# A change to a kernel

A Trainium2 kernel in raw Bass for eight cores. Each change is traced through the code before it is run; then its result is given, and at the end why.

## The inputs

From the reference program:

~~~python
kernel_name = 'mk_seq_postln_d1_jaxref_2048_a02b2d'
def setup_inputs(seed: int = 0):
    np.random.seed(seed)
    _w = jnp.asarray
    def _L0_attn_setup():
        import jax, jax.numpy as jnp
        import numpy as np
        B, S, D, H = (4, 2048, 2048, 16)
        DH = D // H
        key = jax.random.key(seed)
        ks = jax.random.split(key, 11)
        p = 0.02
        return {'x': jax.random.normal(ks[0], (B, S, D), jnp.float32), 'Wq': jax.random.normal(ks[1], (D, D), jnp.float32) * p, 'bq': jax.random.normal(ks[2], (D,), jnp.float32) * p, 'Wk': jax.random.normal(ks[3], (D, D), jnp.float32) * p, 'bk': jax.random.normal(ks[4], (D,), jnp.float32) * p, 'Wv': jax.random.normal(ks[5], (D, D), jnp.float32) * p, 'bv': jax.random.normal(ks[6], (D,), jnp.float32) * p, 'Wo': jax.random.normal(ks[7], (D, D), jnp.float32) * p, 'bo': jax.random.normal(ks[8], (D,), jnp.float32) * p, 'spiral_weight': jax.random.normal(ks[9], (H,), jnp.float32), 'helix_rotation': jax.random.normal(ks[10], (D,), jnp.float32)}
    _L0_attn_in = _L0_attn_setup()
    def _L0_ffn_setup():
        import jax, jax.numpy as jnp
        import numpy as np
        L, N, E, H, K = (2048, 8, 2048, 8192, 8)
        key = jax.random.key(seed)
        ks = jax.random.split(key, 6)
        return {'x': jax.random.normal(ks[0], (L, N, E), dtype=jnp.float32), 'proj1': jax.random.normal(ks[1], (H, E), dtype=jnp.float32) * 0.02, 'proj1_bias': jax.random.normal(ks[2], (H,), dtype=jnp.float32) * 0.02, 'proj2': jax.random.normal(ks[3], (E, H), dtype=jnp.float32) * 0.02, 'proj2_bias': jax.random.normal(ks[4], (E,), dtype=jnp.float32) * 0.02, 'gate_w': jax.random.normal(ks[5], (E, K), dtype=jnp.float32)}
    _L0_ffn_in = _L0_ffn_setup()
    _d = {
        "L0_attn_x": _L0_attn_in["x"],
        "L0_attn_Wq": _L0_attn_in["Wq"],
        "L0_attn_bq": _L0_attn_in["bq"],
        "L0_attn_Wk": _L0_attn_in["Wk"],
        "L0_attn_bk": _L0_attn_in["bk"],
        "L0_attn_Wv": _L0_attn_in["Wv"],
        "L0_attn_bv": _L0_attn_in["bv"],
        "L0_attn_Wo": _L0_attn_in["Wo"],
        "L0_attn_bo": _L0_attn_in["bo"],
        "L0_attn_spiral_weight": _L0_attn_in["spiral_weight"],
        "L0_attn_helix_rotation": _L0_attn_in["helix_rotation"],
        "L0_ffn_proj1": _L0_ffn_in["proj1"],
        "L0_ffn_proj1_bias": _L0_ffn_in["proj1_bias"],
        "L0_ffn_proj2": _L0_ffn_in["proj2"],
        "L0_ffn_proj2_bias": _L0_ffn_in["proj2_bias"],
        "L0_ffn_gate_w": _L0_ffn_in["gate_w"],
    }
    _x0 = _d["L0_attn_x"]
    _d["L0_attn_x"] = jax.random.normal(jax.random.fold_in(jax.random.key(seed), 1), (4, 2048, 2048), dtype=_x0.dtype)
    del _x0
    return _d
~~~

## The kernel

This version passes the check below. Parts that the changes do not touch are left out, as marked.

~~~python
import contextlib
import math
import numpy as np
import concourse.bass as bass
import concourse.mybir as mybir
from concourse.bass_utils import run_bass_kernel_spmd
F32 = mybir.dt.float32
BF16 = mybir.dt.bfloat16
AF = mybir.ActivationFunctionType
ALU = mybir.AluOpType
AX = mybir.AxisListType
PI = math.pi
RSQRT_DH = 1.0 / math.sqrt(128.0)
EPS = 1e-5
NRING = 6
G_P2 = 64
def ring(n):
    return n if n < 2 else (n - 2) % NRING
def ring_full(n):
    return 16 if n < 2 else 16 * ((n - 2) // NRING + 1)
V_SEQ = ([(0, b) for b in range(8)] + [(1, b) for b in range(8)]
         + [(0, b) for b in range(8, 16)] + [(1, b) for b in range(8, 16)]
         + [(c, b) for c in (2, 3) for b in range(16)])
V_POS = {cb: n for n, cb in enumerate(V_SEQ)}
V_JOBS = [4, 3, 3, 2, 3, 3, 3, 3, 4, 4, 4, 4, 4, 0, 0, 0]
def jobs(h):
    return 6 + V_JOBS[h] if h < 13 else 7 if h == 13 else 5 if h == 14 else 0
def job(h, j):
    if h == 13 and j == 6:
        return "k", 15, 0
    if h == 14:
        return ("k", 15, j + 1) if j < 3 else ("q", 15, j - 3)
    if j < 4:
        return "k", h + 1, j
    if j < 6:
        return "q", h + 1, j - 4
    return ("v",) + V_SEQ[20 + sum(V_JOBS[:h]) + j - 6]
def job_ends(h, j):
    if h < 13:
        return (16 * j + 15) // jobs(h)
    return (16 * j + 15) // 8 if j < 6 else 15
def begun(h, tc):
    n = jobs(h) * tc if h < 13 else 8 * tc if h == 14 or tc < 12 else 48 + 4 * tc
    return min(n, 16 * jobs(h))
JOBS = [(h, j) for h in range(16) for j in range(jobs(h))]
JOB_BANK = {job(h, j): 6 + n % 2 for n, (h, j) in enumerate(JOBS)}
def norm_step(h):
    return 13 if h in (3, 13) else 12
def turn(h, tc):
    return 18 * h - (h > 0) + tc + (h > 0 and tc > 2) + (h < 15 and tc > norm_step(h))
def build():
    nc = bass.Bass("TRN2", target_bir_lowering=False)
    xtc = nc.dram_tensor("xtc", [16, 128, 2048], F32, kind="ExternalInput").ap()
    xn = nc.dram_tensor("xn", [1024, 2048], F32, kind="ExternalInput").ap()
    wqt = nc.dram_tensor("wqt", [16, 128, 2048], F32, kind="ExternalInput").ap()
    wkt = nc.dram_tensor("wkt", [16, 128, 2048], F32, kind="ExternalInput").ap()
    wvc = nc.dram_tensor("wvc", [16, 128, 2048], F32, kind="ExternalInput").ap()
    won = nc.dram_tensor("won", [16, 128, 2048], F32, kind="ExternalInput").ap()
    p1t = nc.dram_tensor("p1t", [64, 128, 2048], F32, kind="ExternalInput").ap()
    p2n = nc.dram_tensor("p2n", [4, 16, 128, 2048], F32, kind="ExternalInput").ap()
    bvr = nc.dram_tensor("bvr", [1, 2048], F32, kind="ExternalInput").ap()
    bor = nc.dram_tensor("bor", [1, 2048], F32, kind="ExternalInput").ap()
    b2r = nc.dram_tensor("b2r", [1, 2048], F32, kind="ExternalInput").ap()
    b1b = nc.dram_tensor("b1b", [128, 64], F32, kind="ExternalInput").ap()
    consts = nc.dram_tensor("consts", [128, 68], F32, kind="ExternalInput").ap()
    xbo_scr = nc.dram_tensor("xbo_scr", [1024, 2048], F32, kind="Internal").ap()
    x1_scr = nc.dram_tensor("x1_scr", [1024, 2048], F32, kind="Internal").ap()
    r2_scr = nc.dram_tensor("r2_scr", [1024, 512], F32, kind="Internal").ap()
    out = nc.dram_tensor("out", [1024, 2048], F32, kind="ExternalOutput").ap()
    with contextlib.ExitStack() as ctx:
        def sbuf(name, shape, dt, **kw):
            return ctx.enter_context(nc.sbuf_tensor(name, shape, dt, **kw))
        def sem(name):
            return ctx.enter_context(nc.semaphore(name))
        H = sbuf("H", [128, 65536], BF16, is_transpose_dest=True)
        X = sbuf("X", [128, 16384], BF16, is_transpose_dest=True)
        W = sbuf("W", [128, NRING * 2048], BF16)
        wslab = [W[:, i * 2048:(i + 1) * 2048] for i in range(NRING)]
        b2_bc = sbuf("b2_bc", [128, 2048], F32)
        bo_bc = sbuf("bo_bc", [128, 2048], F32)
        ln_st = [sbuf(f"ln_st{i}", [128, 24 if i < 7 else 30], F32) for i in range(8)]
        ln_mv = [sbuf(f"ln_mv{i}", [128, 2], F32) for i in range(8)]
        ln_cols = sbuf("ln_cols", [128, 24], F32)
        ln_sd, ln_rs, ln_nm = [[ln_cols[:, k * 8 + i:k * 8 + i + 1] for i in range(8)]
                               for k in range(3)]
        eps_sb = sbuf("eps_sb", [128, 1], F32)
        pool_a = [H[:, 49152 + i * 1024:49152 + (i + 1) * 1024] for i in range(16)]
        kbuf2 = [X[:, i * 2048:(i + 1) * 2048] for i in range(2)]
        qbuf = [X[:, 4096 + i * 1024:5120 + i * 1024] for i in range(2)]
        pbuf = [X[:, 6144 + i * 1024:7168 + i * 1024] for i in range(3)]
        acc = X[:, 9216:11264].bitcast(F32)
        rec = X[:, 11264:13312].bitcast(F32)
        avraw = X[:, 13312:15360].bitcast(F32)
        rec15 = H[:, 28672:30720].bitcast(F32)
        avraw15 = H[:, 30720:32768].bitcast(F32)
        sq_q = X[:, 15360:16384]
        wk = [wslab[0], H[:, 63488:65536]]
        wv1 = [H[:, 55296 + i * 2048:57344 + i * 2048] for i in range(4)]
        part = [X[:, i * 1024:(i + 1) * 1024].bitcast(F32) for i in range(16)]
        hl = b2_bc[:, 0:1024].bitcast(BF16)
        bv_bc = [b2_bc[:, 1024 + i * 512:1536 + i * 512] for i in range(2)]
        wo_sb = ([H[:, 32768 + i * 2048:32768 + (i + 1) * 2048] for i in range(4)]
                 + wslab[2:6] + [H[:, 16384 + i * 2048:18432 + i * 2048] for i in range(6)]
                 + [H[:, 12288 + i * 2048:14336 + i * 2048] for i in range(2)])
        xb = [H[:, i * 4096:(i + 1) * 4096].bitcast(F32) for i in range(3)]
        x1bf = [H[:, 40960 + i * 2048:40960 + (i + 1) * 2048] for i in range(2)]
        p1_own = [H[:, 45056 + i * 2048:47104 + i * 2048] for i in range(2)]
        hid = [H[:, i * 1024:(i + 1) * 1024] for i in range(64)]
        x1ld = [bo_bc[:, i * 512:(i + 1) * 512] for i in range(4)]
# ... lines 110 to 122 left out
        cw_sb = sbuf("cw_sb", [128, 16], F32)
        sinv = sbuf("sinv", [128, 16], F32)
        cosv = sbuf("cosv", [128, 16], F32)
        qsc = sbuf("qsc", [128, 16], F32)
        bqs = sbuf("bqs", [128, 16], F32)
        bks = sbuf("bks", [128, 16], F32)
        b1_sb = sbuf("b1_sb", [128, 64], F32)
        ones_sq_sb = sbuf("ones_sq_sb", [128, 128], BF16)
        onesf_sb = sbuf("onesf_sb", [128, 128], F32)
        xpieces = sbuf("xpieces", [128, 1024], F32)
        xpiece = [xpieces[:, i * 512:(i + 1) * 512] for i in range(2)]
        kbuf = [kbuf2[i % 2] for i in range(15)] + [xpieces[:].bitcast(BF16)]
        nmax = sbuf("nmax", [128, 2], F32)
        nsel = sbuf("nsel", [128, 8], F32)
        nbc = sbuf("nbc", [128, 2], F32)
        nprod = sbuf("nprod", [128, 1], F32)
        nroot = sbuf("nroot", [128, 1], F32)
        half_sb = sbuf("half_sb", [128, 1], F32)
        warm = sbuf("warm", [128, 1], F32)
        neg_b = sbuf("neg_b", [128, 16], F32)
        ps = ctx.enter_context(nc.psum_tensor("ps", [128, 4096], F32))
        bank = [ps[:, i * 512:(i + 1) * 512] for i in range(8)]
        pair = [ps[:, 0:1024], ps[:, 1024:2048]]
        ps_av = ps[:, 2048:3072]
        s_bias, s_late = sem("s_bias"), sem("s_late")
        s_bo = sem("s_bo")
        s_bv = [sem("s_bv0"), sem("s_bv1")]
        s_b2 = sem("s_b2")
        s_xt = [sem(f"s_xt{i}") for i in range(8)]
        s_x = [sem(f"s_x{i}") for i in range(16)]
        s_xp = [sem("s_xp0"), sem("s_xp1")]
        s_xbo = [sem("s_xbo0"), sem("s_xbo1")]
        s_wk = [sem("s_wk0"), sem("s_wk1")]
        s_wq = sem("s_wq")
        s_wv = [sem(f"s_wv{i}") for i in range(4)]
        s_wv1 = [sem(f"s_wv1{i}") for i in range(4)]
        s_w = [sem(f"s_w{i}") for i in range(NRING)]
        s_own = [sem("s_own0"), sem("s_own1")]
        s_wo = [sem(f"s_wo{i}") for i in range(16)]
        s_wl = [sem(f"s_wl{i}") for i in range(4)]
        s_xb = [sem(f"s_xb{i}") for i in range(3)]
        s_x1w = [sem(f"s_x1w{i}") for i in range(3)]
        s_x1r = [sem(f"s_x1r{i}") for i in range(4)]
        s_r2w = sem("s_r2w")
        s_r2r = sem("s_r2r")
        s_out = sem("s_out")
        pe_k, pe_q, pe_v = sem("pe_k"), sem("pe_q"), sem("pe_v")
        pe_part, d_part = sem("pe_part"), sem("d_part")
        pe_nsum, pe_nall = sem("pe_nsum"), sem("pe_nall")
        pe_sc, pe_av, pe_den = sem("pe_sc"), sem("pe_av"), sem("pe_den")
        pe_wo = sem("pe_wo")
        pe_f1, pe_p2, pe_f2 = sem("pe_f1"), sem("pe_p2"), sem("pe_f2")
        pe_last = sem("pe_last")
        a_trig, a_k, a_q = sem("a_trig"), sem("a_k"), sem("a_q")
        a_ksq, a_qsq, a_exp = sem("a_ksq"), sem("a_qsq"), sem("a_exp")
        a_av, a_den = sem("a_av"), sem("a_den")
        a_sd1, a_x1 = sem("a_sd1"), sem("a_x1")
        a_gelu, a_sd2 = sem("a_gelu"), sem("a_sd2")
        a_out = sem("a_out")
        d_trig, d_const, d_v = sem("d_trig"), sem("d_const"), sem("d_v")
        d_nsel, d_nprod = sem("d_nsel"), sem("d_nprod")
        d_acc, d_hl, d_norm = sem("d_acc"), sem("d_hl"), sem("d_norm")
        d_xbo, d_r1 = sem("d_xbo"), sem("d_r1")
        d_mv1, d_x1bf = sem("d_mv1"), sem("d_x1bf")
        d_r2, d_mv2, d_nm2 = sem("d_r2"), sem("d_mv2"), sem("d_nm2")
        d_out = sem("d_out")
        g_root, g_negb = sem("g_root"), sem("g_negb")
        g_out = sem("g_out")
        def x_t(c, i):
            return H[:, c * 8192 + i * 512:c * 8192 + (i + 1) * 512]
        def v_blk(c, b):
            o = 32768 + (c % 2) * 8192 + b * 512
            return H[:, o:o + 512]
        def half(i, n=1024):
            return slice(i * n, (i + 1) * n)
        block = ctx.enter_context(nc.Block())
        @block.sync
        def _(e):
            e.dma_start(out=consts_sb[:], in_=consts[:]).then_inc(s_bias, 16)
            def load_bv(c):
                e.dma_start(out=bv_bc[c % 2],
                            in_=bvr[:, half(c, 512)].to_broadcast([128, 512]),
                            ).then_inc(s_bv[c % 2], 16)
            load_bv(0)
            load_bv(1)
            e.wait_ge(d_v, 18)
            e.dma_start(out=b1_sb[:], in_=b1b[:]).then_inc(s_late, 16)
            e.dma_start(out=bo_bc[:], in_=bor.to_broadcast([128, 2048]),
                        ).then_inc(s_bo, 16)
            for i in range(33):
                if i == 5:
# ... lines 214 to 236 left out
            e.wait_ge(d_v, 64)
            e.wait_ge(pe_den, 16)
            e.dma_start(out=b2_bc[:], in_=b2r.to_broadcast([128, 2048])).then_inc(s_b2, 16)
            x1t = X[:].rearrange("p (i c) -> p i c", c=1024)
            for s in range(8):
# ... lines 242 to 254 left out
            def x1_load(n):
                p, s = divmod(n, 8)
                e.dma_start(out=x1ld[n % 4],
                            in_=x1_scr[s * 128:(s + 1) * 128, half(p, 512)],
                            ).then_inc(s_x1r[n % 4], 16)
# ... lines 260 to 271 left out
                            ).then_inc(s_r2r, 16)
            for s in range(8):
                rows = slice(s * 128, (s + 1) * 128)
                if s < 4:
                    e.wait_ge(d_r2, 25 + s)
                    x1_load(28 + s)
                e.wait_ge(d_out, 2 * s + 1)
                e.dma_start(out=out[rows, 1536:2048], in_=r2[3][s]).then_inc(s_out, 16)
                e.wait_ge(g_out, s + 1)
                e.dma_start(out=out[rows, 1024:1536], in_=r2[2][s]).then_inc(s_out, 16)
                e.wait_ge(d_out, 2 * s + 2)
                e.dma_start(out=out[rows, 512:1024], in_=r2[1][s]).then_inc(s_out, 16)
            e.wait_ge(s_out, 512)
        @block.gpsimd
        def _(e):
            def load(dst, src, done):
                e.dma_start(out=dst, in_=src, max_dma_last_dim=8192).then_inc(done, 16)
            for g in range(4):
                load(H[:, half(g, 2048)], xtc[g], s_x[g])
                load(wslab[2 + g], wvc[g], s_wv[g])
                load(H[:, half(4 + g, 2048)], xtc[4 + g], s_x[4 + g])
                load(wv1[g], wvc[4 + g], s_wv1[g])
            load(wk[0], wkt[0], s_wk[0])
            load(wslab[1], wqt[0], s_wq)
            for i in range(8, 16):
                load(H[:, half(i, 2048)], xtc[i], s_x[i])
            load(wk[1], wkt[1], s_wk[1])
            for h in range(16):
                if h < 15:
                    if h < 14:
                        e.wait_ge(pe_k, 4 * (h + 1))
                        load(wk[h % 2], wkt[h + 2], s_wk[h % 2])
                    e.wait_ge(pe_q, 2 * (h + 1))
                    load(wslab[1], wqt[h + 1], s_wq)
                e.wait_ge(d_nprod, h + 1)
                e.tensor_tensor(nroot[:], nprod[:], half_sb[:], ALU.pow).then_inc(g_root, 1)
                e.wait_ge(g_root, h + 1)
                e.tensor_single_scalar(neg_b[:, h:h + 1], nroot[:], -1.0,
                                       ALU.mult).then_inc(g_negb, 1)
                if h == 1:
                    e.wait_ge(pe_v, 24)
                    for g in range(4):
                        load(wslab[2 + g], wvc[8 + g], s_wv[g])
                if h == 9:
                    e.wait_ge(pe_v, 48)
                    for g in range(4):
                        load(wslab[2 + g], wvc[12 + g], s_wv[g])
                if h == 12:
                    e.wait_ge(pe_av, 192)
                    for d in range(4):
                        load(wo_sb[d], won[d], s_wo[d])
                if h == 13:
                    e.wait_ge(pe_v, 64)
                    for d in range(4, 8):
                        load(wo_sb[d], won[d], s_wo[d])
                if h == 14:
                    e.wait_ge(pe_k, 64)
# ... lines 329 to 331 left out
            for d in range(14, 16):
                load(wo_sb[d], won[d], s_wo[d])
            def slab(n, src):
                load(wslab[ring(n)], src, s_w[ring(n)])
            for n in range(2):
                slab(n, p1t[n])
# ... lines 338 to 363 left out
        def _(t):
            def k_mm(h, c, i, b):
                return t.matmul(bank[b], wk[h % 2][:, half(i, 128)], x_t(c, i),
                                start=(i == 0), stop=(i == 15))
            def q_mm(c, i, b):
                return t.matmul(bank[b], wslab[1][:, half(i, 128)], x_t(c, i),
                                start=(i == 0), stop=(i == 15))
            def v_mm(c, blk, i, b, i0=0, i1=16):
                w = wv1[i // 4] if c == 1 else wslab[2 + i // 4]
                return t.matmul(bank[b], x_t(blk // 4, i)[:, half(blk % 4, 128)],
                                w[:, half(i % 4, 512)],
                                start=(i == i0), stop=(i == i1 - 1))
            def norm_sums(h, dst):
                t.wait_ge(a_ksq, 2 * (h + 1))
                t.wait_ge(a_qsq, 2 * (h + 1))
                for c in range(4):
                    t.matmul(dst[32 * c:32 * c + 32, 0:512], ones_sq_sb[:, 0:32],
                             hl[:, half(c, 512)], start=True, stop=True)
                for c in range(4):
                    ins = t.matmul(dst[32 * c:32 * c + 32, 512:768],
                                   ones_sq_sb[:, 0:32], sq_q[:, half(c, 256)],
                                   start=True, stop=True)
                ins.then_inc(pe_nsum, 1)
            def norm_all(h, dst):
                t.wait_ge(d_nsel, h + 1)
                t.matmul(dst[:, 0:8], onesf_sb[:], nsel[:], start=True,
                         stop=True).then_inc(pe_nall, 1)
            for g in range(4):
# ... lines 392 to 407 left out
            def k_job(c, b):
                for i in range(16):
                    if i % 4 == 0:
                        t.wait_ge(s_x[4 * c + i // 4], 16)
                    ins = k_mm(0, c, i, b)
                ins.then_inc(pe_k, 1)
            def q_job(c, b):
                for i in range(16):
                    ins = q_mm(c, i, b)
                ins.then_inc(pe_q, 1)
            def v_job(blk, b, i0=0, i1=16):
                for i in range(i0, i1):
                    ins = v_mm(0, blk, i, b)
                if i1 == 16:
                    ins.then_inc(pe_v, 1)
# ... lines 423 to 446 left out
            def filler(h, u):
                j, i = divmod(u, 16)
                kind, hd, c = job(h, j)
                b = JOB_BANK[job(h, j)]
                if i == 0:
# ... lines 452 to 454 left out
                    else:
# ... lines 456 to 460 left out
                        else:
                            t.wait_ge(d_v, V_POS[hd2, c2] + 1)
                if kind == "k":
                    if c == 0 and i == 0:
                        t.wait_ge(s_wk[hd % 2], 16 * (hd // 2 + 1))
                    ins = k_mm(hd, c, i, b)
                    if i == 15:
                        ins.then_inc(pe_k, 1)
                elif kind == "q":
                    if c == 0 and i == 0:
                        t.wait_ge(s_wq, 16 * (hd + 1))
                    ins = q_mm(c, i, b)
                    if i == 15:
                        ins.then_inc(pe_q, 1)
                else:
                    if hd >= 2 and c == 0 and i % 4 == 0:
                        t.wait_ge(s_wv[i // 4], 16 * hd)
                    ins = v_mm(hd, c, i, b)
                    if i == 15:
                        ins.then_inc(pe_v, 1)
            def fill(h, u0, u1):
                for u in range(u0, u1):
                    filler(h, u)
            def p_v(n):
                h, tc = divmod(n, 16)
                t.wait_ge(a_exp, n + 1)
                if tc == 0 and h > 0:
                    t.wait_ge(a_av, h)
                if h % 4 == 0 and tc in (0, 12, 13, 14, 15):
                    t.wait_ge(d_v, V_POS[h // 4, max(11, tc)] + 1)
                for sc in range(2):
                    ins = t.matmul(bank[4 + sc], v_blk(h // 4, tc)[:, half(h % 4, 128)],
                                   pbuf[n % 3][:, half(sc, 512)],
                                   start=(tc == 0), stop=(tc == 15))
                ins.then_inc(pe_av, 1)
            def denom(h, dst):
                t.wait_ge(d_hl, h + 1)
                for sc in range(2):
                    for part in range(2):
                        ins = t.matmul(dst[:, half(sc, 512)], ones_sq_sb[:],
                                       hl[:, half(2 * part + sc, 512)],
                                       start=(part == 0), stop=(part == 1))
                ins.then_inc(pe_den, 1)
            def wo_ready(d):
                t.wait_ge(s_wo[d], 16)
                t.wait_ge(d_norm, d + 1)
            def wo_mm(s, d, c):
                ins = t.matmul(bank[s * 4 + c], pool_a[d][:, half(s, 128)],
                               wo_sb[d][:, half(c, 512)], start=(d == 0), stop=(d == 15))
                if d == 15:
                    ins.then_inc(pe_wo, 1)
            def wo_fill(d):
                wo_ready(d)
                for c in (2, 3):
                    wo_mm(1, d, c)
            for h in range(16):
                t.wait_ge(a_k, 4 * (h + 1))
                t.wait_ge(a_q, 2 * (h + 1))
                for tc in range(16):
                    n = 16 * h + tc
                    k = turn(h, tc)
                    if n == 1:
                        t.wait_ge(d_nprod, 1)
                    elif tc == 3 and h > 0:
                        t.wait_ge(a_exp, n)
                    elif tc == 4 and h > 0:
                        t.wait_ge(a_den, h)
                    elif tc == norm_step(h) + 1 and h < 15:
                        t.wait_ge(a_exp, n)
# ... lines 530 to 579 left out
            for d in range(14):
                for c in (0, 1):
                    wo_mm(1, d, c)
                if d == 5:
                    t.wait_ge(a_exp, 256)
                    denom(15, pair[1])
            t.wait_ge(a_den, 16)
            for d in range(14):
                for c in (2, 3):
# ... lines 589 to 672 left out
        def _(a):
            a.wait_ge(d_trig, 1)
            a.activation(out=sinv[:], in_=w_sb[:], func=AF.Sin)
            a.drain()
            a.activation(out=cosv[:], in_=cw_sb[:], func=AF.Sin).then_inc(a_trig, 1)
            a.activation(out=warm[:], in_=eps_sb[:], func=AF.Exp)
            a.wait_ge(d_const, 1)
            def k_out(h, c):
                a.wait_ge(pe_k, 4 * h + c + 1)
                a.activation(out=kbuf[h][:, half(c, 512)], in_=k_from(h, c),
                             func=AF.Identity, scale=sinv[:, h:h + 1],
                             bias=bks[:, h:h + 1]).then_inc(a_k, 1)
            def q_out(h, c):
                a.wait_ge(pe_q, 2 * h + c + 1)
                a.activation(out=qbuf[h % 2][:, half(c, 512)], in_=q_from(h, c),
                             func=AF.Identity, scale=qsc[:, h:h + 1],
                             bias=bqs[:, h:h + 1]).then_inc(a_q, 1)
            def k_from(h, c):
                return bank[(0, 1, 6, 7)[c] if h == 0 else JOB_BANK["k", h, c]]
            def q_from(h, c):
                return bank[2 + c if h == 0 else JOB_BANK["q", h, c]]
            def k_square(h, i):
                a.wait_ge(a_k, 4 * h + 2 * i + 2)
                a.activation(out=hl[:, half(i)], in_=kbuf[h][:, half(i)],
                             func=AF.Square).then_inc(a_ksq, 1)
            def q_square(h, c0, c1):
                a.wait_ge(a_q, 2 * h + c1)
                a.activation(out=sq_q[:, c0 * 512:c1 * 512],
                             in_=qbuf[h % 2][:, c0 * 512:c1 * 512],
                             func=AF.Square).then_inc(a_qsq, c1 - c0)
            def p_v_out(h):
                a.wait_ge(pe_av, 16 * (h + 1))
                if 0 < h < 15:
                    a.wait_ge(d_norm, h)
                a.activation(out=avraw if h < 15 else avraw15, in_=ps_av, func=AF.Copy).then_inc(a_av, 1)
            def denom_out(h, src):
                a.wait_ge(pe_den, h + 1)
                a.activation(out=rec if h < 15 else rec15, in_=src, func=AF.Copy).then_inc(a_den, 1)
            a.wait_ge(d_v, 16)
            k_out(0, 0)
            k_out(0, 1)
            k_square(0, 0)
            q_out(0, 0)
            q_out(0, 1)
            q_square(0, 0, 2)
            k_out(0, 2)
            k_out(0, 3)
            k_square(0, 1)
            for h in range(16):
                for tc in range(16):
                    n = 16 * h + tc
                    if tc == 0:
                        a.wait_ge(g_negb, h + 1)
                    if n >= 3:
                        a.wait_ge(pe_av, n - 2)
                        a.wait_ge(d_acc, n - 2)
                    a.wait_ge(pe_sc, n + 1)
                    a.activation(out=pbuf[n % 3], in_=pair[turn(h, tc) % 2], func=AF.Exp,
                                 bias=neg_b[:, h:h + 1]).then_inc(a_exp, 1)
                    if tc == 0 and h > 0:
                        p_v_out(h - 1)
                    if tc == 2 and h > 0:
                        denom_out(h - 1, pair[(turn(h, 2) + 1) % 2])
                    for j in range(jobs(h)):
                        kind, hd, c = job(h, j)
                        if job_ends(h, j) == tc and kind == "k":
                            if (hd, c) == (15, 0):
                                a.wait_ge(s_xbo[0], 256)
                                a.wait_ge(s_xbo[1], 256)
                            k_out(hd, c)
                        if job_ends(h, j) == tc and kind == "q":
                            q_out(hd, c)
                    if h < 15:
# ... lines 746 to 757 left out
            for s in range(8):
                a.wait_ge(d_mv1, s + 1)
                a.activation(out=ln_sd[s][:], in_=ln_mv[s][:, 1:2], func=AF.Sqrt,
                             bias=eps_sb[:]).then_inc(a_sd1, 1)
                a.wait_ge(d_x1bf, s + 1)
                a.activation(out=xb[s % 3], in_=xb[s % 3], func=AF.Identity,
                             scale=ln_rs[s][:], bias=ln_nm[s][:]).then_inc(a_x1, 1)
            a.wait_ge(s_late, 16)
            for ho in range(64):
                a.wait_ge(pe_f1, ho + 1)
                if ho == 0:
                    a.wait_ge(s_x1w[0], 48)
                    a.wait_ge(s_x1w[1], 48)
                    a.wait_ge(s_x1w[2], 32)
                a.activation(out=hid[ho], in_=ps[:, half(ho % 4)], func=AF.Gelu,
                             bias=b1_sb[:, ho:ho + 1]).then_inc(a_gelu, 1)
            for s in range(8):
                a.wait_ge(d_mv2, s + 1)
                a.activation(out=ln_sd[s][:], in_=ln_mv[s][:, 1:2], func=AF.Sqrt,
                             bias=eps_sb[:]).then_inc(a_sd2, 1)
                a.wait_ge(d_nm2, s + 1)
                a.activation(out=r2[0][s], in_=r2[0][s], func=AF.Identity,
                             scale=ln_rs[s][:], bias=ln_nm[s][:]).then_inc(a_out, 1)
                a.wait_ge(a_out, s + 1)
# ... lines 782 to 784 left out
        def _(v):
            v.memset(eps_sb[:], EPS)
            v.memset(half_sb[:], 0.5)
            v.memset(ones_sq_sb[:], 1.0)
            v.memset(onesf_sb[:], 1.0)
            v.wait_ge(s_bias, 16)
# ... lines 791 to 812 left out
            def v_out(c, blk, b):
                v.wait_ge(pe_v, V_POS[c, blk] + 1)
                if c >= 2 and blk == 0:
                    v.wait_ge(s_bv[c % 2], 32)
                    v.wait_ge(pe_av, 64 * (c - 1))
                v.tensor_add(v_blk(c, blk), bank[b], bv_bc[c % 2]).then_inc(d_v, 1)
            def norm_pick(h, src):
                v.wait_ge(pe_nsum, h + 1)
                v.tensor_reduce(nmax[:, 0:1], src[:, 0:512], AX.X, ALU.max)
                v.tensor_reduce(nmax[:, 1:2], src[:, 512:768], AX.X, ALU.max)
                v.drain()
                v.tensor_scalar(nsel[:, 0:4], pick4_sb, nmax[:, 0:1], None, ALU.mult)
                v.tensor_scalar(nsel[:, 4:8], pick4_sb, nmax[:, 1:2], None,
                                ALU.mult).then_inc(d_nsel, 1)
            def norm_out(h, src):
                v.wait_ge(pe_nall, h + 1)
                v.tensor_reduce(nbc[:], src[:, 0:8].rearrange("p (n f) -> p n f", n=2),
                                AX.X, ALU.max)
                v.drain()
                if h > 0:
                    v.wait_ge(g_root, h)
                v.tensor_scalar(nprod[:], nbc[:, 0:1], nbc[:, 1:2], 1e-30, ALU.mult,
                                ALU.add).then_inc(d_nprod, 1)
            def recip(h, i):
                v.wait_ge(a_den, h + 1)
                r = rec if h < 15 else rec15
                v.reciprocal(r[:, half(i, 256)], r[:, half(i, 256)])
            def normalise(h):
                v.wait_ge(a_av, h + 1)
                v.drain()
                v.tensor_mul(pool_a[h], avraw if h < 15 else avraw15,
                             rec if h < 15 else rec15).then_inc(d_norm, 1)
            def add_bo(i):
                v.wait_ge(s_xp[i % 2], 16 * (i // 2 + 1))
                v.tensor_add(xpiece[i % 2], xpiece[i % 2],
                             bo_bc[:, half(i % 4, 512)]).then_inc(d_xbo, 1)
            for g in range(4):
                v.drain()
                for a in range(16):
                    c, blk = V_SEQ[a]
                    if g < 3:
                        v.wait_ge(pe_part, 16 * g + a + 1)
                    else:
                        v.wait_ge(pe_v, a + 1)
                    if g == 0 and a % 8 == 0:
                        v.wait_ge(s_bv[c], 16)
                    if g < 3:
                        v.tensor_add(part[a], bank[a % 8],
                                     bv_bc[c] if g == 0 else part[a]).then_inc(d_part, 1)
                    else:
                        v.tensor_add(v_blk(c, blk), bank[a % 8], part[a]).then_inc(d_v, 1)
            for blk in range(8, 12):
                v_out(0, blk, 4 + blk % 2)
                if blk == 10:
                    norm_pick(0, pair[1])
            norm_out(0, pair[1])
            for h in range(16):
                for tc in range(16):
                    n = 16 * h + tc
                    if tc == norm_step(h) and h < 15:
                        norm_pick(h + 1, pair[(turn(h, tc) + 1) % 2])
                    if tc == norm_step(h) + 1 and h < 15:
                        norm_out(h + 1, pair[(turn(h, tc - 1) + 1) % 2])
                    if tc == 1:
                        v.wait_ge(a_exp, n + 1)
                        v.drain()
                        v.tensor_add(acc, pbuf[(n - 1) % 3], pbuf[n % 3]).then_inc(d_acc, 2)
                    if tc > 1:
                        v.wait_ge(a_exp, n + 1)
                        v.drain()
                        v.tensor_add(acc, acc, pbuf[n % 3]).then_inc(d_acc, 1)
                    if 0 < h < 15 and 3 <= tc <= 6:
                        recip(h - 1, tc - 3)
                    if 0 < h < 15 and tc == 7:
                        normalise(h - 1)
                    if 0 < h < 12 and tc in (1, 8, 10) and (h, tc) != (11, 10):
                        if h == 1 and tc == 1:
                            v.wait_ge(s_bo, 16)
                        add_bo(3 * h - 3 + (1, 8, 10).index(tc))
                    for j in range(jobs(h)):
                        kind, c, blk = job(h, j)
                        if job_ends(h, j) == tc and kind == "v":
                            v_out(c, blk, JOB_BANK[kind, c, blk])
                    if tc == 15:
                        v.drain()
                        v.tensor_copy(hl[:, half(0)], acc)
                        v.drain()
                        v.tensor_sub(hl[:, half(1)], acc, hl[:, half(0)]).then_inc(d_hl, 1)
            for h in (14, 15):
                for i in range(4):
                    recip(h, i)
                normalise(h)
            for s in range(8):
                v.wait_ge(s_xb[s % 3], 16 * (s // 3 + 1))
                for c in range(4):
                    v.wait_ge(pe_wo, 4 * s + c + 1)
                    v.tensor_add(xb[s % 3][:, half(c, 512)], bank[(s % 2) * 4 + c],
                                 xb[s % 3][:, half(c, 512)]).then_inc(d_r1, 1)
                    v.drain()
                    v.bn_stats(ln_st[s][:, c * 6:(c + 1) * 6], xb[s % 3][:, half(c, 512)])
                v.drain()
                v.bn_aggr(ln_mv[s][:], ln_st[s][:, 0:24]).then_inc(d_mv1, 1)
                v.wait_ge(a_sd1, s + 1)
                v.reciprocal(ln_rs[s][:], ln_sd[s][:])
                v.drain()
                v.scalar_tensor_tensor(ln_nm[s][:], ln_mv[s][:, 0:1], -1.0, ln_rs[s][:],
                                       ALU.mult, ALU.mult)
                v.drain()
# ... lines 921 to 925 left out
            def add_b2(n):
                v.wait_ge(s_x1r[n % 4], 16 * (n // 4 + 1))
                v.tensor_add(x1ld[n % 4], x1ld[n % 4], b2_bc[:, half(n // 8, 512)])
            for p in range(4):
                r_p = r2a if p == 0 else r2[p]
                for s in range(8):
# ... lines 932 to 935 left out
                        v.drain()
                    elif s >= 4 and p < 3:
                        add_b2(n)
                        v.drain()
                    if p == 3 and s == 5:
                        v.wait_ge(pe_p2, 56)
                        v.tensor_add(r_p[7], bank[7], x1ld[3])
                    if p == 3 and s == 7:
                        for hf in range(2):
                            cs = half(hf, 256)
                            v.wait_ge(pe_last, hf + 1)
                            v.tensor_add(r_p[7][:, cs], bank[hf][:, 0:256], r_p[7][:, cs])
                            v.drain()
                            v.bn_stats(ln_st[7][:, 18 + hf * 6:24 + hf * 6], r_p[7][:, cs])
                    else:
                        if s < 7:
                            v.wait_ge(pe_f2, 7 * p + s + 1)
                        else:
                            v.wait_ge(pe_p2, 16 * p + 16)
                        if p == 2 and s == 0:
                            v.wait_ge(s_r2w, 128)
                        v.tensor_add(r_p[s], bank[s], x1ld[n % 4]).then_inc(d_r2, 1)
                        v.drain()
                        v.bn_stats(ln_st[s][:, p * 6:(p + 1) * 6], r_p[s])
                    if p == 3:
                        if s == 0:
                            v.wait_ge(s_r2r, 128)
                        v.drain()
                        v.bn_aggr(ln_mv[s][:], ln_st[s][:]).then_inc(d_mv2, 1)
                        v.wait_ge(a_sd2, s + 1)
                        v.reciprocal(ln_rs[s][:], ln_sd[s][:])
                        v.drain()
                        v.scalar_tensor_tensor(ln_nm[s][:], ln_mv[s][:, 0:1], -1.0,
                                               ln_rs[s][:], ALU.mult,
                                               ALU.mult).then_inc(d_nm2, 1)
                        v.drain()
                        for c in (3, 1):
                            v.tensor_scalar(r2[c][s], r2[c][s], ln_rs[s][:], ln_nm[s][:],
                                            ALU.mult, ALU.add).then_inc(d_out, 1)
    return nc
def stage_inputs(L0_attn_x, L0_attn_Wq, L0_attn_bq, L0_attn_Wk, L0_attn_bk,
                 L0_attn_Wv, L0_attn_bv, L0_attn_Wo, L0_attn_bo,
                 L0_attn_spiral_weight, L0_attn_helix_rotation,
                 L0_ffn_proj1, L0_ffn_proj1_bias, L0_ffn_proj2,
                 L0_ffn_proj2_bias, L0_ffn_gate_w):
    f = np.float32
    p2 = np.asarray(L0_ffn_proj2, f)
    def slabs(W, oc, ec):
        A = np.asarray(W, f).T
        return np.ascontiguousarray(
            A.reshape(ec, 128, oc, 128).transpose(2, 1, 0, 3)
        ).reshape(oc, 128, ec * 128)
    def chunks(A):
        return np.ascontiguousarray(
            A.reshape(4, 4, 128, 4, 512).transpose(3, 0, 2, 1, 4)
        ).reshape(16, 128, 2048)
    pick4 = np.zeros((128, 4), f)
    for n in range(4):
        pick4[32 * n, n] = 1
    def by_head(a):
        return np.asarray(a, f).reshape(16, 128).T
    consts = np.concatenate(
        [by_head(L0_attn_helix_rotation), by_head(L0_attn_bq), by_head(L0_attn_bk),
         np.tile(np.asarray(L0_attn_spiral_weight, f), (128, 1)), pick4], axis=1)
# ... lines 1000 to 1017 left out
    for c in range(8):
        b, half = divmod(c, 2)
# ... lines 1020 to 1025 left out
        in_maps.append(m)
    return in_maps
def kernel(**inputs):
    in_maps = stage_inputs(**inputs)
    nc = build()
    res = run_bass_kernel_spmd(nc, in_maps, core_ids=list(range(8)))
    out = np.empty((4, 2048, 2048), np.float32)
    for c in range(8):
        b, half = divmod(c, 2)
        out[b, half * 1024:(half + 1) * 1024, :] = res.results[c]["out"]
    return out
~~~

## The check

Each version is built for the chip and then run in the instruction-level simulator with its race detector on. The run must end, and the outputs must be finite and agree with the reference within bounds. A version can fail by a data race, a semaphore race, a deadlock, NaN or inf, wrong values, a read of memory that it has not written, or a refusal by the build. The simulator fills memory that was never written with NaN and refuses most reads of bytes that still belong to an earlier tile. The race detector takes semaphore waits and drains, with what follows from them, as order. Queue order serves between TensorE's matmuls and transposes, except in the row-tile case below; on another engine it does not order a compute instruction's write after an earlier compute instruction's read, whatever the distance. It also counts as data races, when nothing orders them, two engines on one PSUM bank and 32-partition quadrant, reads included; two matmuls from different row tiles of one tiling mode into one bank and quadrant; and two Pool instructions in which different Q7 cores both read or both write the same 16 partitions, the cores being counted from each operand's start partition. A wait on an engine's compute instruction covers its earlier compute instructions. Most reads of SBUF or PSUM bytes last written under another tensor's name are refused, padding included.

## Change 1, to the kernel above

~~~diff
--- before.py
+++ after.py
@@ -65,6 +65,7 @@
     consts = nc.dram_tensor("consts", [128, 68], F32, kind="ExternalInput").ap()
     xbo_scr = nc.dram_tensor("xbo_scr", [1024, 2048], F32, kind="Internal").ap()
     x1_scr = nc.dram_tensor("x1_scr", [1024, 2048], F32, kind="Internal").ap()
+    rec_scr = nc.dram_tensor("rec_scr", [4, 256], F32, kind="Internal").ap()
     r2_scr = nc.dram_tensor("r2_scr", [1024, 512], F32, kind="Internal").ap()
     out = nc.dram_tensor("out", [1024, 2048], F32, kind="ExternalOutput").ap()
     with contextlib.ExitStack() as ctx:
@@ -78,7 +79,8 @@
         wslab = [W[:, i * 2048:(i + 1) * 2048] for i in range(NRING)]
         b2_bc = sbuf("b2_bc", [128, 2048], F32)
         bo_bc = sbuf("bo_bc", [128, 2048], F32)
-        ln_st = [sbuf(f"ln_st{i}", [128, 24 if i < 7 else 30], F32) for i in range(8)]
+        rec4 = sbuf("rec4", [128, 256], F32)
+        ln_st = [rec4[:, i * 24:i * 24 + (24 if i < 7 else 30)] for i in range(8)]
         ln_mv = [sbuf(f"ln_mv{i}", [128, 2], F32) for i in range(8)]
         ln_cols = sbuf("ln_cols", [128, 24], F32)
         ln_sd, ln_rs, ln_nm = [[ln_cols[:, k * 8 + i:k * 8 + i + 1] for i in range(8)]
@@ -148,6 +150,7 @@
         s_bo = sem("s_bo")
         s_bv = [sem("s_bv0"), sem("s_bv1")]
         s_b2 = sem("s_b2")
+        s_rst, s_rec = sem("s_rst"), sem("s_rec")
         s_xt = [sem(f"s_xt{i}") for i in range(8)]
         s_x = [sem(f"s_x{i}") for i in range(16)]
         s_xp = [sem("s_xp0"), sem("s_xp1")]
@@ -182,6 +185,7 @@
         d_trig, d_const, d_v = sem("d_trig"), sem("d_const"), sem("d_v")
         d_nsel, d_nprod = sem("d_nsel"), sem("d_nprod")
         d_acc, d_hl, d_norm = sem("d_acc"), sem("d_hl"), sem("d_norm")
+        d_rec = sem("d_rec")
         d_xbo, d_r1 = sem("d_xbo"), sem("d_r1")
         d_mv1, d_x1bf = sem("d_mv1"), sem("d_x1bf")
         d_r2, d_mv2, d_nm2 = sem("d_r2"), sem("d_mv2"), sem("d_nm2")
@@ -297,6 +301,12 @@
                 load(H[:, half(i, 2048)], xtc[i], s_x[i])
             load(wk[1], wkt[1], s_wk[1])
             for h in range(16):
+                if 0 < h < 15:
+                    e.wait_ge(d_rec, h)
+                    e.dma_start(out=rec_scr[:], in_=rec4[0:128:32, :]).then_inc(s_rst, 16)
+                    e.wait_ge(s_rst, 16 * h)
+                    e.dma_start(out=rec, in_=rec_scr.rearrange("a b -> (a b)").unsqueeze(0)
+                                .to_broadcast([128, 1024])).then_inc(s_rec, 16)
                 if h < 15:
                     if h < 14:
                         e.wait_ge(pe_k, 4 * (h + 1))
@@ -495,6 +505,14 @@
                 ins.then_inc(pe_av, 1)
             def denom(h, dst):
                 t.wait_ge(d_hl, h + 1)
+                if h < 14:
+                    for part in range(2):
+                        for c in range(4):
+                            ins = t.matmul(dst[32 * c:32 * c + 32, 0:256], ones_sq_sb[:, 0:32],
+                                           hl[:, half(4 * part + c, 256)],
+                                           start=(part == 0), stop=(part == 1))
+                    ins.then_inc(pe_den, 1)
+                    return
                 for sc in range(2):
                     for part in range(2):
                         ins = t.matmul(dst[:, half(sc, 512)], ones_sq_sb[:],
@@ -707,7 +725,11 @@
                 a.activation(out=avraw if h < 15 else avraw15, in_=ps_av, func=AF.Copy).then_inc(a_av, 1)
             def denom_out(h, src):
                 a.wait_ge(pe_den, h + 1)
-                a.activation(out=rec if h < 15 else rec15, in_=src, func=AF.Copy).then_inc(a_den, 1)
+                if h < 14:
+                    a.activation(out=rec4[:], in_=src[:, 0:256], func=AF.Copy).then_inc(a_den, 1)
+                else:
+                    a.activation(out=rec if h < 15 else rec15, in_=src,
+                                 func=AF.Copy).then_inc(a_den, 1)
             a.wait_ge(d_v, 16)
             k_out(0, 0)
             k_out(0, 1)
@@ -839,6 +861,8 @@
                 v.reciprocal(r[:, half(i, 256)], r[:, half(i, 256)])
             def normalise(h):
                 v.wait_ge(a_av, h + 1)
+                if h < 14:
+                    v.wait_ge(s_rec, 16 * (h + 1))
                 v.drain()
                 v.tensor_mul(pool_a[h], avraw if h < 15 else avraw15,
                              rec if h < 15 else rec15).then_inc(d_norm, 1)
@@ -881,9 +905,10 @@
                         v.wait_ge(a_exp, n + 1)
                         v.drain()
                         v.tensor_add(acc, acc, pbuf[n % 3]).then_inc(d_acc, 1)
-                    if 0 < h < 15 and 3 <= tc <= 6:
-                        recip(h - 1, tc - 3)
-                    if 0 < h < 15 and tc == 7:
+                    if 0 < h < 15 and tc == 3:
+                        v.wait_ge(a_den, h)
+                        v.reciprocal(rec4[:], rec4[:]).then_inc(d_rec, 1)
+                    if 0 < h < 15 and tc == 11:
                         normalise(h - 1)
                     if 0 < h < 12 and tc in (1, 8, 10) and (h, tc) != (11, 10):
                         if h == 1 and tc == 1:
@@ -961,7 +986,7 @@
                         if s == 0:
                             v.wait_ge(s_r2r, 128)
                         v.drain()
-                        v.bn_aggr(ln_mv[s][:], ln_st[s][:]).then_inc(d_mv2, 1)
+                        v.bn_aggr(ln_mv[s][:], ln_st[s]).then_inc(d_mv2, 1)
                         v.wait_ge(a_sd2, s + 1)
                         v.reciprocal(ln_rs[s][:], ln_sd[s][:])
                         v.drain()
~~~

### Trace

1. Hunks in order.
 - `rec_scr`: DRAM [4, 256] F32, new.
 - `rec4`: SBUF [128, 256] F32, new; the eight `ln_st` tensors become slices of it.
 - Semaphores `s_rst`, `s_rec`, `d_rec`: new.
 - Pool loop: for 0 < h < 15, a wait on `d_rec`, a DMA of `rec4[0:128:32, :]` to `rec_scr`, a wait on `s_rst`, and a broadcast DMA into `rec`. All stand at the top of the iteration.
 - `denom`: for h < 14, eight 32-column matmuls into columns 0:256 of `dst`.
 - `denom_out`: for h < 14, copies 256 columns into `rec4`.
 - `normalise`: for h < 14, also waits on `s_rec`.
 - Vector loop: four `recip` calls at tc 3 to 6 become one reciprocal of `rec4` at tc 3; `normalise` moves from tc 7 to tc 11.
 - `bn_aggr`: takes `ln_st[s]` without `[:]`.

2. Does `rec4` fit, and do the slices stay inside it? Slice i starts at 24i; the last is 168:198, inside 256. They do not overlap. The old tensors took 7*96+120 = 792 bytes and the new one takes 1024, so growth is 232. Printed large tensors: H 131072, X 32768, W 24576, `b2_bc` 8192, `bo_bc` 8192, `xpieces` 4096, together 208896 against about 208 KiB. Small ones: `rec4` 1024, `ln_mv` 64, `ln_cols` 96, `b1_sb` 256, `ones_sq_sb` 256, `onesf_sb` 512, consts 272, seven [128, 16] tensors 448, the rest under 100. That is about 3.0 KiB of about 3.8 KiB. Lines 110 to 122 are partly left out, but the visible sum fits.

3. Are the new matmuls right? `half(4 * part + c, 256)` gives c*256 for part 0 (hi half of `hl`) and 1024+c*256 for part 1 (lo half). Outputs start at partition 32c, one quadrant each. The Trainium skill's PSUM page says a first matmul clears bits per bank and quadrant, so the four groups in one bank are independent. Part 1 then adds where part 0 set the bits. Partition 32c holds the sums of acc columns 256c to 256c+255. All 128 partitions are written before ACT reads `src[:, 0:256]`. Values close.

4. Does the layout through DRAM match? Rows 0, 32, 64, 96 go to `rec_scr` rows 0 to 3; flattened, element 256c+j is the reciprocal for acc column 256c+j. The broadcast to [128, 1024] matches `rec`, F32 [128, 1024]. The strided partition is in dim 0 of a DMA source. This closes.

5. Could `rec4` be overwritten while the store reads it? ACT writes it for head h in iteration h+1 at tc 2, after `p_v_out(h)` at tc 0 with `a.wait_ge(d_norm, h)`. That increment is from `normalise(h-1)`, which waited for `s_rec` at 16h, issued after `e.wait_ge(s_rst, 16 * h)`. Ordered. For h = 0 it is the first write.

6. Could `rec` be overwritten while being multiplied? The broadcast in Pool iteration h follows `d_rec` >= h, from a Vector instruction after `normalise(h-2)`. A wait on it covers the earlier multiply. For head 14, ACT writes `rec` directly after `d_norm` >= 14, the increment of `normalise(13)`. `rec_scr` is rewritten only after the next `d_rec`, which follows the Vector wait on `s_rec`. No race there.

7. What does the Pool queue owe others after its new waits? The rest of iteration h does the `wk`/`wslab[1]` loads, then `e.wait_ge(d_nprod, h + 1)`, the pow with `g_root`, and the multiply with `g_negb`. A sequencer wait blocks everything after it on that queue. So `g_negb` = h+1 now requires `d_rec` >= h. Is `d_rec` = h reachable without `g_negb` = h+1?

8. Trace h = 0. Pool skips the new block, and `g_negb` becomes 1. ACT at h=0 tc 0 needs `g_negb` >= 1 and passes. Head 0 exps run, `a_exp` up to 16.

9. Trace h = 1.
 - Pool: `e.wait_ge(d_rec, h)` needs `d_rec` >= 1. `g_negb` stays at 1.
 - Vector: the only increment of `d_rec` is `v.reciprocal(rec4[:], rec4[:]).then_inc(d_rec, 1)` at h=1, tc=3. Before it in Vector order, tc 1 runs `v.wait_ge(a_exp, n + 1)` with n = 17, needing `a_exp` >= 18; tc 2 needs 19 and tc 3 needs 20. The reciprocal itself also needs `a_den` >= 1.
 - ACT: h=1, tc=0 runs `a.wait_ge(g_negb, h + 1)`, needing 2, before the exp for n = 16. `a_exp` cannot pass 16. `denom_out(0)`, which gives `a_den`, stands at tc 2 behind that wait.
 - The cycle: Pool waits for Vector's `d_rec`, Vector waits for ACT's `a_exp` 18, ACT waits for Pool's `g_negb` 2. All three edges are printed.

10. Can something open the cycle? Another increment of `g_negb` would have to come from Pool; the printed ones are one per iteration. Pool lines 329 to 331 follow `if h == 14` and 338 to 363 come after the loop, so neither is reached. Vector lines 791 to 812 come before its main loop and `d_rec` is a name new to this change, so no unseen line increments it. ACT lines 746 to 757 come after the wait at h=1 tc=0. The cycle holds on every schedule.

11. Secondary effect: the loads of `wk` for head 3 and `wq` for head 2 sit behind the same wait, so PE also starves in head 1. That adds a second dependency but is not needed.

12. `ln_st` uses: written only in the layer-norm phases, after the last `rec4` use. `ln_st[s]` is already an access pattern, so dropping `[:]` is harmless.

13. Weighing. Numerics, aliasing and order of `rec4`, `rec` and `rec_scr` all close. The certain fault is the placement of the Pool wait ahead of the `neg_b` work its own producer needs. It is met at the start of head 1, before the first reshape DMA is ever issued, and nothing changed earlier races or reads unwritten memory. The forecast is a hang.

Verdict before the run: it deadlocks (chance of passing: 2 in 100).

### Result

The version deadlocked.

~~~text
DeadlockException: Deadlock detected!
simulate(): machine quiescent with 5 timeline(s) still parked — deadlock:
  Core 0: PL waits for DVE, DVE waits for ACT, ACT waits for PL.
  Core 0: PL is stuck at I-402 (EventSemaphore, just before kernel.py:306): d_rec (Sem224) is 0 and must be >= 1. DVE I-12488 (Reciprocal, kernel.py:910) would add 1, but comes 13 instructions after I-12475, where DVE is stuck; 13 more instructions would add to it.
  Core 0: DVE is stuck at I-12475 (EventSemaphore, just before kernel.py:903): a_exp (Sem208) is 16 and must be >= 18. ACT I-10708 (Activation, kernel.py:752) would add 1, but comes 4 instructions after I-10704, where ACT is stuck; 239 more instructions would add to it.
  Core 0: ACT is stuck at I-10704 (EventSemaphore, just after kernel.py:752): g_negb (Sem234) is 1 and must be >= 2. PL I-413 (TensorScalarPtr, kernel.py:319) would add 1, but comes 11 instructions after I-402, where PL is stuck; 14 more instructions would add to it.
  Core 0: SP is stuck at I-54 (EventSemaphore, just before kernel.py:231): d_xbo (Sem225) is 0 and must be >= 1. DVE I-12480 (TensorTensor, kernel.py:871) would add 1, but comes 5 instructions after I-12475, where DVE is stuck; 31 more instructions would add to it.
  Core 0: PE is stuck at I-1706 (EventSemaphore, just before kernel.py:502): a_exp (Sem208) is 16 and must be >= 17. ACT I-10708 (Activation, kernel.py:752) would add 1, but comes 4 instructions after I-10704, where ACT is stuck; 239 more instructions would add to it.
~~~

## Trying a fix

Step 9 found it: PL stuck on `d_rec` 0 of 1, DVE on `a_exp` 16 of 18, ACT on `g_negb` 1 of 2. The repair moves the reshape block behind Pool's `g_negb` increment, leaving it ahead of the later conditional loads.

~~~diff
--- before.py
+++ after.py
@@ -302,10 +302,4 @@
             load(wk[1], wkt[1], s_wk[1])
             for h in range(16):
-                if 0 < h < 15:
-                    e.wait_ge(d_rec, h)
-                    e.dma_start(out=rec_scr[:], in_=rec4[0:128:32, :]).then_inc(s_rst, 16)
-                    e.wait_ge(s_rst, 16 * h)
-                    e.dma_start(out=rec, in_=rec_scr.rearrange("a b -> (a b)").unsqueeze(0)
-                                .to_broadcast([128, 1024])).then_inc(s_rec, 16)
                 if h < 15:
                     if h < 14:
@@ -319,4 +313,10 @@
                 e.tensor_single_scalar(neg_b[:, h:h + 1], nroot[:], -1.0,
                                        ALU.mult).then_inc(g_negb, 1)
+                if 0 < h < 15:
+                    e.wait_ge(d_rec, h)
+                    e.dma_start(out=rec_scr[:], in_=rec4[0:128:32, :]).then_inc(s_rst, 16)
+                    e.wait_ge(s_rst, 16 * h)
+                    e.dma_start(out=rec, in_=rec_scr.rearrange("a b -> (a b)").unsqueeze(0)
+                                .to_broadcast([128, 1024])).then_inc(s_rec, 16)
                 if h == 1:
                     e.wait_ge(pe_v, 24)
~~~

`g_negb` reaches h+1 and the query weights for head h+1 are issued before Pool waits for `d_rec` h, which Vector gives at tc 3. The value weights behind `pe_v` 48 are first needed late in head 9, after that wait. No count or space changes. The remaining risks are the strided store, which no run has yet reached, and left-out waits on `d_norm`, which now comes at tc 11. Both look small. Chance of passing: 85 in 100.

The patched version passed the check.

The run confirms that the cycle is gone and that the strided store and the broadcast, tested together, pass; the patched version was not run on a chip. The patch cures the fault and keeps the whole change. The loads at h = 1, 9, 12, 13 and 14 still wait behind `d_rec` and the store, as they did in change 1. The left-out waits on `d_norm` were a stated risk; the try could not check them in the printed lines, and only the run that passed speaks for them.

## Why change 1 failed

The rule comes from the code and the message: a wait on an in-order queue holds back everything after it, including the increments its own producer needs. Before the change, the Pool waits ahead of `g_negb` in iteration h >= 1 were on `pe_k`, `pe_q` and `d_nprod`, whose counts come from work of head h-1 or earlier, and on `g_root`, which Pool's own `pow` just before gives.

A chip would hang too (not run): the three waits can never be met, and the Trainium skill's page "Debugging Trainium Hangs" names an unsatisfiable set of semaphore waits as a cause.

The trace in hindsight. The forecast was right, and step 9 decided it. Step 10 properly excluded another increment of `d_rec`, and one of `g_negb` in Pool's lines. Its reason for ACT lines 746 to 757 is wrong: they begin in the loop body under `if h < 15:`, so the first of them are also reached in head 0, before the wait at h=1 tc=0. The message settles that point, since `a_exp` is 16 at the wait, so those lines added nothing to it.

In step 11, the held `wqt[2]` load would indeed stop the head 2 q jobs in head 1. The message shows PE parked earlier, on `a_exp` >= 17, while the `wkt[3]` load is first needed in head 2.

The patched version's pass agrees with the closures of steps 2 to 6 and 12 on space, values, `rec4`, `rec` and `rec_scr`. Step 2 rested partly on left-out lines. No second fault was named.

To carry over. When a new wait is put on an in-order queue, list the increments and DMAs that stand after it, in the same iteration or later, and check whether the awaited increment needs one of them, directly or through other engines.
